# A change to a kernel

A Trainium2 kernel in Tile. Each change is traced through the code before it is run; then its result is given, and at the end why.

## The kernel

This version passes the check below. Parts that the changes do not touch are left out, as marked.

~~~python
import math
from contextlib import ExitStack
import concourse.bass as bass
import concourse.tile as tile
from concourse import mybir
from concourse.masks import make_identity
from concourse._compat import with_exitstack
F32 = mybir.dt.float32
AF = mybir.ActivationFunctionType
ALU = mybir.AluOpType
AX = mybir.AxisListType
PSUM = bass.MemoryType.PSUM
P = 128
# ... lines 14 to 16 left out
TAPS = 9
FB = 512
EPS = 1e-5
# ... lines 20 to 45 left out
):
    count = _fast(tc, x, norm_w, norm_b, qkv_wt, qkv_b, proj_wt, proj_b,
                  w1, alpha1, gamma1, beta1, w2, alpha2, gamma2, beta2, out, ctx)
    with tc.If(count > 0):
# ... lines 50 to 60 left out
def _fast_body(ctx, tc, x, norm_w, norm_b, qkv_wt, qkv_b, proj_wt, proj_b,
               w1, alpha1, gamma1, beta1, w2, alpha2, gamma2, beta2, out, cnt):
    nc = tc.nc
    B, C, H, W = x.shape
    assert C == P and W == 64
    N = H * W
    RB = FB // W
    NB = N // FB
    NK = N // P
    KB = FB // P
    SCALE = D ** -0.5
    PW = W + 2
    const = ctx.enter_context(tc.tile_pool(name="const", bufs=1))
    small = ctx.enter_context(tc.tile_pool(name="small", bufs=2))
    def column(v, name):
        t = const.tile([P, 1], F32, name=name)
        nc.gpsimd.dma_start(out=t, in_=v.rearrange("(c o) -> c o", o=1))
        return t
    gavg = const.tile([P, P], F32, name="gavg")
    nc.gpsimd.memset(gavg, 1.0 / GROUP)
    g3 = gavg.rearrange("p (g i) -> p g i", i=GROUP)
    nc.gpsimd.affine_select(out=g3, in_=g3, compare_op=ALU.is_ge, fill=0.0, base=0,
                            pattern=[[-GROUP, P // GROUP], [0, GROUP]], channel_multiplier=1)
    nc.gpsimd.affine_select(out=g3, in_=g3, compare_op=ALU.is_ge, fill=0.0, base=GROUP - 1,
# ... lines 85 to 92 stand in the diff
    nc.gpsimd.memset(worst, 0.0)
    nw, nb = column(norm_w, "nw"), column(norm_b, "nb")
    wqkv = const.tile([P, 3 * P], F32, name="wqkv")
    nc.gpsimd.dma_start(out=wqkv, in_=qkv_wt)
    bkq = const.tile([P, 2], F32, name="bkq")
    nc.gpsimd.dma_start(out=bkq[:, 0:1], in_=qkv_b[P : 2 * P].rearrange("(c o) -> c o", o=1))
    nc.gpsimd.dma_start(out=bkq[:, 1:2], in_=qkv_b[0:P].rearrange("(c o) -> c o", o=1))
    bv = const.tile([P, P], F32, name="bv")
    nc.gpsimd.dma_start(out=bv, in_=qkv_b[2 * P : 3 * P].partition_broadcast(P))
    wp = const.tile([P, P], F32, name="wp")
    nc.gpsimd.dma_start(out=wp, in_=proj_wt)
    bp = column(proj_b, "bp")
    bn = [(column(gamma1, "gamma1"), column(beta1, "beta1")),
          (column(gamma2, "gamma2"), column(beta2, "beta2"))]
    def rsqrt_eps(var, name):
        r = small.tile([P, 1], F32, name=name, tag="rs")
        nc.vector.tensor_scalar(r, var, EPS, None, ALU.add)
        nc.gpsimd.tensor_tensor(r, r, mhalf, ALU.pow)
        return r
    dram = ctx.enter_context(tc.tile_pool(name="dram", bufs=1, space=bass.MemoryType.DRAM))
    wq = [const.tile([P, TAPS, P], F32R, name="wq0")]
    wqd = dram.tile([P, TAPS, P], F32, name="wqd")
    alpha_s = []
    gfac = 1.0 / math.sqrt(float(P * P * TAPS) * QP)
    def quant_tasks(pool):
        tasks = []
        for i, (w, alpha) in enumerate(((w1, alpha1), (w2, alpha2))):
            al = const.tile([P, 1], F32, name=f"al{i}")
            nc.gpsimd.dma_start(out=al, in_=alpha.partition_broadcast(P))
            t = {n: const.tile([P, 1], F32, name=f"{n}{i}")
                 for n in ("ag", "a_s", "a_c", "a_h", "a_l", "inv", "ninv")}
            alpha_s.append(t["a_s"])
            def scalars(al=al, t=t):
                nc.vector.tensor_scalar(t["ag"], al, gfac, None, ALU.mult)
                nc.vector.tensor_tensor(t["a_s"], al, t["ag"], ALU.subtract)
                nc.vector.tensor_tensor(t["a_s"], t["ag"], t["a_s"], ALU.add)
                nc.vector.tensor_scalar(t["a_c"], t["a_s"], 4097.0, None, ALU.mult)
                nc.vector.tensor_tensor(t["a_h"], t["a_c"], t["a_s"], ALU.subtract)
                nc.vector.tensor_tensor(t["a_h"], t["a_c"], t["a_h"], ALU.subtract)
                nc.vector.tensor_tensor(t["a_l"], t["a_s"], t["a_h"], ALU.subtract)
                nc.vector.reciprocal(t["inv"], t["a_s"])
                nc.vector.tensor_scalar(t["ninv"], t["inv"], -1.0, None, ALU.mult)
                yield
            tasks.append(scalars)
            for c in range(3):
                def taps(i=i, c=c, w=w, t=t):
# ... lines 139 to 142 left out
                    yield
                    nc.vector.tensor_scalar(q0, wr, t["inv"], -8.0, ALU.mult, ALU.max)
                    nc.vector.tensor_scalar(q0, q0, 8.0, None, ALU.min)
                    nc.vector.tensor_scalar(qh, q0, SPLIT, None, ALU.add)
                    yield
                    nc.vector.tensor_scalar(qh, qh, SPLIT, None, ALU.subtract)
                    nc.vector.tensor_tensor(ql, q0, qh, ALU.subtract)
                    nc.vector.scalar_tensor_tensor(wr, qh, t["a_h"], wr, ALU.mult, ALU.subtract)
                    yield
                    nc.vector.scalar_tensor_tensor(wr, qh, t["a_l"], wr, ALU.mult, ALU.add)
                    nc.vector.scalar_tensor_tensor(wr, ql, t["a_h"], wr, ALU.mult, ALU.add)
                    nc.vector.scalar_tensor_tensor(wr, ql, t["a_l"], wr, ALU.mult, ALU.add)
                    yield
                    nc.vector.scalar_tensor_tensor(q0, wr, t["ninv"], q0, ALU.mult, ALU.add)
                    nc.vector.tensor_scalar(q0, q0, QN, QP, ALU.max, ALU.min)
                    nc.vector.tensor_scalar(q0, q0, ROUND, None, ALU.add)
                    cs = slice(3 * c, 3 * c + 3)
                    if i == 0:
                        nc.vector.tensor_scalar(wq[0][:, cs, :], q0, ROUND, None, ALU.subtract)
# ... lines 162 to 167 stand in the diff
    pss = ctx.enter_context(tc.tile_pool(name="pss", bufs=3, space=PSUM))
    psa = ctx.enter_context(tc.tile_pool(name="psa", bufs=2, space=PSUM))
    y0 = [dram.tile([P, N], F32, name=f"y0_{b}") for b in range(B)]
    BR = 2 * RB
    KW = (BR + 2) * PW
    att = ExitStack()
    vpool = att.enter_context(tc.tile_pool(name="vpool", bufs=NB + 1))
    qpool = att.enter_context(tc.tile_pool(name="qpool", bufs=2))
    stage = att.enter_context(tc.tile_pool(name="stage", bufs=1))
# ... lines 177 to 179 left out
    sums = att.enter_context(tc.tile_pool(name="sums", bufs=2))
# ... lines 181 to 183 left out
    def f32(t):
        return t.bitcast(F32)
    def x_chunk(b, j):
        return x[b].rearrange("c h w -> c (h w)")[:, j * FB : (j + 1) * FB]
    def load_x(b, j):
        t = xpool.tile([P, FB], F32, name=f"x{b}_{j}", tag="x")
        nc.sync.dma_start(out=t, in_=x_chunk(b, j))
        return t
    norm = {}
    def norm_parts(b, st):
        mv = small.tile([P, 2], F32, name=f"mv{b}", tag="mv")
        mean = small.tile([P, 1], F32, name=f"mean{b}", tag="mean")
        dv = small.tile([P, 1], F32, name=f"dv{b}", tag="dv")
        gm = {}
        def zero():
            nc.vector.bn_aggr(mv, st.rearrange("p j s -> p (j s)"))
        def one():
# ... lines 201 to 210 stand in the diff
        def four():
            r = rsqrt_eps(gm[1][:, 0:1], f"gr{b}")
# ... lines 213 to 220 stand in the diff
            nc.vector.tensor_copy(cb, c.to_broadcast([P, P]))
            norm[b] = [wn, c, cb]
        def five():
            wn, c, cb = norm[b]
# ... lines 225 to 240 stand in the diff
            nc.tensor.matmul(out[cs, :], w[:, cs], x, start=True, stop=True)
    def project_parts(b, j, xin, start=False):
        for u, n, shape in ((kd, "kd", [2, P, FB]), (qd, "qd", [2, P, FB]), (vd, "vd", [P, FB])):
            if (b, j) not in u:
# ... lines 245 to 251 stand in the diff
        def staged(n, what):
            if start:
                t = ppool.tile([P, HEADS, FB], F32, name=f"{what}st{b}_{j}", tag="p")[:, :n, :]
            else:
                tag = "kq"[j % 2] if what == "q" and b == 0 else what
                t = stage.tile([P, n, FB], F32, name=f"{what}st{b}_{j}", tag=tag)
            return t
        halves = [slice(i * FB // 2, (i + 1) * FB // 2) for i in range(2)]
        def mm(what, o, i):
            if i == 0:
                ps[what] = bank(what)
            cs = halves[i]
            banded(ps[what][:, cs], norm[b][0][:, o : o + P], xin()[:, cs])
        def parts(what, o, dst):
            t = staged(2, what)
            bias = norm[b][1][:, o : o + 1]
            hi, lo = (t[:, i, :].bitcast(F32R) for i in range(2))
            nc.scalar.activation(hi, ps[what], AF.Identity, bias=bias)
            nc.vector.scalar_tensor_tensor(lo, ps[what], bias, t[:, 0, :], ALU.add, ALU.subtract)
            if start and j == 0:
                direct(what, t)
            else:
                (nc.sync if start else nc.gpsimd).dma_start(out=dst[b, j].rearrange("s p n -> p s n"), in_=t)
        def mmv(i):
            if i == 0:
                ps["v"] = bank("v")
            for i in range(i * KB // 2, (i + 1) * KB // 2):
                banded(ps["v"][:, i * P : (i + 1) * P], xin()[:, i * P : (i + 1) * P],
                       norm[b][0][:, 2 * P : 3 * P])
        def evac_v():
            if b == 0:
                v = vs[b, j] = vpool.tile([P, KB, P], F32, name=f"v{b}_{j}", tag="v")
# ... lines 284 to 286 left out
            nc.vector.tensor_tensor(v.rearrange("p (i f) -> p i f", f=P),
                                    ps["v"].rearrange("p (i f) -> p i f", f=P),
                                    norm[b][2].unsqueeze(1).to_broadcast([P, KB, P]), ALU.add)
            if b > 0:
                nc.gpsimd.dma_start(out=vd[b, j], in_=v)
        return dict(k=(lambda: mm("k", P, 0), lambda: mm("k", P, 1), lambda: parts("k", 0, kd)),
                    q=(lambda: mm("q", 0, 0), lambda: mm("q", 0, 1), lambda: parts("q", 1, qd)),
                    v=(lambda: mmv(0), lambda: mmv(1), evac_v))
    def k_tile(b, j):
        ks[b, j] = stack_tile(f"k{b}_{j}")[:, : 2 * FB].rearrange("p (g n) -> p g n", n=FB)
        return ks[b, j]
    def q_tile(b, j):
        qs[b, j] = qpool.tile([P, 2, 2, FB], F32R, name=f"q{b}_{j}", tag="q")
# ... lines 300 to 311 stand in the diff
                    eng.dma_start(out=f32(u)[s * D : (s + 1) * D, g, :, :], in_=src)
    def load_k(b, j):
        k = k_tile(b, j)
        for s in range(4):
            i, part = divmod(s, 2)
            src = kd[b, j][part].rearrange("(g i d) n -> i d g n", i=2, d=D)
            nc.sync.dma_start(out=f32(k)[s * D : (s + 1) * D, :, :], in_=src[i])
    def load_v(b, j):
        v = vs[b, j] = vpool.tile([P, KB, P], F32, name=f"v{b}_{j}", tag="v")
        nc.sync.dma_start(out=v.rearrange("p i f -> p (i f)"), in_=vd[b, j])
    def load_q(b, j):
        q = q_tile(b, j)
        src = qd[b, j].rearrange("s (g i d) n -> i g d s n", i=2, d=D)
        for s in range(4):
            for g in range(2):
# ... lines 327 to 336 stand in the diff
        b, qb = blocks[n]
        q, k = qs[b, qb], ks[b, kt // KB]
        c0 = (kt % KB) * P
        if half == 0:
            pts[step] = ppool.tile([P, HEADS, FB], F32, name=f"p{n}_{kt}", tag="p")
        s = pss.tile([P, 2, FB], F32, name=f"s{n}_{kt}_{half}", tag="s")
        for part in range(2):
            for i in range(2):
                r = slice(64 * i, 64 * (i + 1))
                nc.tensor.matmul(s[:, i, :], k[r, half, c0 : c0 + P], q[r, half, part, :],
                                 start=(part == 0), stop=(part == 1))
        nc.scalar.activation(pts[step][:, 2 * half : 2 * half + 2, :], s, AF.Exp, scale=SCALE)
    def weights(step, half):
        n, kt = divmod(step, NK)
        v = vs[blocks[n][0], kt // KB]
        pt = pts[step]
        if kt == 0 and half == 0:
            acc[n] = psa.tile([P, FB], F32, name=f"acc{n}", tag="a")
        cs = slice(half * FB // 2, (half + 1) * FB // 2)
        for h in range(HEADS):
            nc.tensor.matmul(acc[n][h * D : (h + 1) * D, cs], v[:, kt % KB, h * D : (h + 1) * D],
                             pt[:, h, cs], start=(kt == 0 and half == 0),
# ... lines 359 to 366 stand in the diff
                nc.gpsimd.dma_start(out=msum[n], in_=pt, accum_op=ALU.add)
        elif kt == 1:
            rsum[n] = sums.tile([P, HEADS, FB], F32, name=f"r{n}", tag="r")
            nc.vector.tensor_tensor(rsum[n], pts[step - 1], pt, ALU.add)
        elif kt > 1:
            nc.vector.tensor_tensor(rsum[n], rsum[n], pt, ALU.add)
    def finish_parts(n):
        b, qb = blocks[n]
# ... lines 375 to 377 left out
        def copy():
            nc.scalar.copy(av, acc[n])
        def total(r, first, end, cs=slice(0, FB)):
            if "l" not in t:
                t["l"] = psa.tile([P, FB], F32, name=f"l{n}", tag="a")
            for h in range(HEADS):
                nc.tensor.matmul(t["l"][h * D : (h + 1) * D, cs], ones, r[:, h, cs],
                                 start=first, stop=end)
        def merge():
            nc.gpsimd.dma_start(out=rsum[n], in_=msum[n], accum_op=ALU.add)
        def evacuate():
            t["ls"] = stage.tile([P, FB], F32, name=f"ls{n}", tag="ls")
            nc.scalar.copy(t["ls"], t["l"])
        def sums(i):
            total(rsum[n], True, True, slice(i * FB // 2, (i + 1) * FB // 2))
            if i == 1:
                evacuate()
        def sums_at_once():
            total(msum[n], True, False)
            total(rsum[n], False, True)
            evacuate()
            for j in range(4):
# ... lines 400 to 405 stand in the diff
                nc.vector.tensor_tensor(worst[:, 0:1], worst[:, 0:1], m, ALU.add)
        def spread():
            t["lq"] = rpool.tile([P, FB // D], F32, name=f"lq{n}", tag="lq")
            nc.sync.dma_start(out=t["lq"], in_=t["ls"][0:P:D, :])
        def invert():
            t["rq"] = rpool.tile([P, FB // D], F32, name=f"rq{n}", tag="rq")
# ... lines 412 to 416 left out
        def gather():
            nc.sync.dma_start(out=rc, in_=t["rd"].unsqueeze(1).to_broadcast([HEADS, D, FB]))
        def weigh():
            nc.vector.tensor_tensor(av, av, rc, ALU.mult)
        def residual():
            t["x"] = load_x(b, qb)
        def project():
            t["o"] = psa.tile([P, FB], F32, name=f"po{n}", tag="a")
            banded(t["o"], wp, av)
# ... lines 426 to 432 stand in the diff
    def border(t, g):
        nc.gpsimd.memset(f32(t)[:, :, 0:1], 0.0)
        nc.gpsimd.memset(f32(t)[:, :, W + 1 : W + 2], 0.0)
        r0, r1 = g * BR - 1, g * BR + BR + 1
        if r0 < 0:
            nc.gpsimd.memset(f32(t)[:, 0, 1 : 1 + W], 0.0)
        if r1 > H:
            nc.gpsimd.memset(f32(t)[:, BR + 1, 1 : 1 + W], 0.0)
        lo, hi = max(r0, 0), min(r1, H)
        return f32(t)[:, lo - r0 : hi - r0, 1 : 1 + W], lo, hi
    def split(t, name):
        hi, lo = band_tile(f"hi{name}"), band_tile(f"lo{name}")
        nc.vector.tensor_copy(hi, f32(t))
        nc.vector.tensor_tensor(lo, f32(t), f32(hi), ALU.subtract)
        return hi, lo
    raw, ready = {}, {}
    def load_band(b, g):
        raw[b, g] = t = band_tile(f"t0_{b}_{g}")
        inner, lo, hi = border(t, g)
        nc.sync.dma_start(out=inner, in_=y0[b].rearrange("p (h w) -> p h w", w=W)[:, lo:hi, :])
    def split_band(b, g):
        ready[0, b, g] = split(raw[b, g], f"0_{b}_{g}")
    halves = [ppool.tile([P, HEADS, FB], F32, name=f"xh{i}", tag="p") for i in range(2)]
# ... lines 456 to 466 stand in the diff
        load_k(b, j)
        load_v(b, j)
    for what, j in (("k", 0), ("q", 0), ("k", 1), ("v", 0), ("k", 2), ("v", 1), ("k", 3), ("v", 2),
# ... lines 470 to 475 stand in the diff
    def fetch(b, j):
        xin[b, j] = load_x(b, j)
    def schedule(n, before):
        b, qb = blocks[n]
        todo = []
        ends = [p for p in range(2 * NK - 2) if (2 * n * NK + p) % 3 == 2]
        two = b + 1 < B and qb in ((3, 4, 5) if b == 0 else (2, 3))
        def at_half(p, f):
            todo.append((p, f))
        def add(kt, f):
            todo.append((2 * kt + 1, f))
        def visit(i, first, second, evacuate=None, split=True):
            at_half(ends[i], first)
            e = ends[i + 1 if split else i]
            at_half(e, second)
            if evacuate:
                at_half(e + 1, evacuate)
            return e
        if before:
            add(1, before["merge"])
            e = visit(5 if two else 4 if n == 1 else 6, lambda: before["sums"](0), lambda: before["sums"](1),
                      split=not two and n != 1)
            at_half(e + 2, before["spread"])
            at_half(e + 6, before["invert"])
            at_half(e + 8, before["gather"])
            at_half(e + 12, before["residual"])
            at_half(ends[18] - 4, before["weigh"])
            at_half(ends[18], before["project"])
            at_half(ends[18] + 2, before["store"])
        if n + 1 < len(blocks):
            add(24 if n == 0 else 14, lambda: load_q(*blocks[n + 1]))
        if n == 0:
            for i, what, j in ((0, "k", 4), (2, "k", 5), (4, "v", 4), (6, "k", 6), (8, "v", 5),
                               (10, "k", 7), (12, "q", 1), (14, "v", 6), (16, "v", 7)):
                visit(i, *first_chunk(j, what, False), split=False)
                if what == "k":
                    at_half(ends[i] + 5, lambda j=j: load_k(0, j))
# ... lines 513 to 515 left out
        if n == 1:
            for i, j in zip((0, 2, 8, 10, 12, 14), range(2, NB)):
                if j > 3:
                    at_half(ends[i - 3], lambda j=j: fetch(0, j))
                visit(i, *project_parts(0, j, lambda j=j: xin[0, j])["q"], split=False)
        qn = qb if b else qb - 1
        if b + 1 < B:
            if qn == 1:
                st = small.tile([P, NB, 6], F32, name=f"st{b + 1}", tag="st")
                for j in range(NB):
                    add(3 * j // 2, lambda j=j: fetch(b + 1, j))
                    add(3 * j // 2 + 3, lambda j=j: nc.vector.bn_stats(st[:, j, :], xin[b + 1, j]))
                late[b] = norm_parts(b + 1, st)
                add(15, late[b][0])
                for i in (0, 1):
# ... lines 531 to 538 stand in the diff
                chunks = {1: (), 2: (0, 1), 3: (2, 3), 4: (4,), 5: (5,), 6: (6,), 7: (7,)}
            for i, j in enumerate(chunks.get(qb, ())):
                p = project_parts(b + 1, j, lambda j=j: xin[b + 1, j])
                if not two:
                    for what, i in dict(k=1, q=10, v=13).items():
                        visit(i, *p[what])
                    continue
                for what, e in (dict(k=2, q=7, v=9) if i == 0 else dict(k=11, q=13, v=15)).items():
                    visit(e, *p[what], split=False)
                if i == 1:
                    add(8, lambda j=j: fetch(b + 1, j))
            if qn > 0 and qb + 1 in chunks:
                add(22, lambda j=chunks[qb + 1][0]: fetch(b + 1, j))
            if qb == NB - 1:
                for j in range(NB - 1):
# ... lines 554 to 567 stand in the diff
    at = {"pair": 0, "half": 0}
    todo, parts = [], {}
    def side(p):
        while todo and todo[0][0] <= p:
            todo.pop(0)[1]()
    def run_scores(count):
        for _ in range(min(count, 2 * steps - at["pair"])):
            scores(at["pair"])
            at["pair"] += 1
    def run_weights(count):
        for _ in range(min(count, 2 * steps - at["half"])):
            n, p = divmod(at["half"], 2 * NK)
# ... lines 580 to 584 left out
            if p == 2 * NK - 3:
                parts[n] = finish_parts(n)
            if p == 2 * NK - 1:
                parts[n]["copy"]()
            else:
                side(p)
    run_scores(3)
    while at["half"] < 2 * steps:
        run_scores(3)
        run_weights(3)
# ... lines 595 to 654 stand in the diff
        bad = small.tile([P, 1], F32, name="bad")
        nc.vector.tensor_scalar(bad, big, LIMIT, None, ALU.is_gt)
        nbad = psa.tile([P, FB], F32, name="nbad", tag="a")
        nc.tensor.matmul(nbad[0:1, 0:1], bad, ones[:, 0:1], start=True, stop=True)
        nc.vector.tensor_copy(cnt, nbad[0:1, 0:1])
    def first(m):
        if m == 5:
            count_bad()
        if m == 6:
            nc.vector.tensor_copy(wq[1], raw_w)
        if m + 3 < len(bandlist):
            load_band(*bandlist[m + 3])
        if m + 2 < len(bandlist) and m > 0:
            split_band(*bandlist[m + 2])
    a1, c1 = layer(0, first, early)
    def relu_rows(b, g, t, r0, r1):
        inner, lo, hi = t["inner"]
        a, e = max(r0 + g * BR - 1, lo), min(r1 + g * BR - 1, hi)
        nc.scalar.activation(inner[:, a - lo : e - lo, :],
                             cv[b].rearrange("p (h w) -> p h w", w=W)[:, a:e, :], AF.Relu,
                             bias=c1, scale=a1)
        nc.vector.tensor_copy(t["hi"][:, r0:r1, :], f32(t["t"])[:, r0:r1, :])
        nc.vector.tensor_tensor(t["lo"][:, r0:r1, :], f32(t["t"])[:, r0:r1, :],
                                f32(t["hi"])[:, r0:r1, :], ALU.subtract)
    def relu_band(b, g, pieces=((0, BR + 2),)):
        t = {n: band_tile(f"{n}1_{b}_{g}") for n in ("t", "hi", "lo")}
        t["inner"] = border(t["t"], g)
# ... lines 682 to 688 stand in the diff
    def load_res(b, i):
        if b < B - 1:
            t = mid.tile([P, HN], F32, name=f"res{b}_{i}")
        else:
            t = f32(stack_tile(f"res{b}_{i}"))[:, :HN]
        res[b, i] = t
        nc.sync.dma_start(out=t, in_=y0[b][:, i * HN : (i + 1) * HN])
    def second(m):
        if m + 2 < len(bandlist):
            relu_band(*bandlist[m + 2])
        if m < 4 * B - 4:
            load_res(m // 4, m % 4)
    a2, c2 = layer(1, second, [])
    for i in range(4):
# ... lines 703 to 713 stand in the diff
    tc: tile.TileContext,
    x: bass.AP,
    norm_w: bass.AP,
    norm_b: bass.AP,
    qkv_wt: bass.AP,
    qkv_b: bass.AP,
# ... lines 720 to 730 left out
):
    nc = tc.nc
    B, C, H, W = x.shape
    assert C == P and W == 64
    N = H * W
    RB = FB // W
    NB = N // FB
    NK = N // P
    SCALE = D ** -0.5
    const = ctx.enter_context(tc.tile_pool(name="const", bufs=1))
    small = ctx.enter_context(tc.tile_pool(name="small", bufs=2))
    xp = [const.tile([P, H + 2, W + 2], F32, name=f"xp{b}") for b in range(B)]
    def rows(t, r, n):
        return t[:, 1 + r : 1 + r + n, 1 : 1 + W]
    def zero_border(eng, t):
        eng.memset(t[:, 0, :], 0.0)
        eng.memset(t[:, H + 1, :], 0.0)
        eng.memset(t[:, 1 : H + 1, 0:1], 0.0)
        eng.memset(t[:, 1 : H + 1, W + 1 : W + 2], 0.0)
    Q = H // 4
    for b in range(B):
        for j in range(4):
            eng = nc.sync if b or j % 2 == 0 else nc.scalar
            eng.dma_start(out=rows(xp[b], j * Q, Q), in_=x[b, :, j * Q : (j + 1) * Q, :])
    def column(v, name):
        t = const.tile([P, 1], F32, name=name)
        nc.gpsimd.dma_start(out=t, in_=v.rearrange("(c o) -> c o", o=1))
        return t
    ident = const.tile([P, P], F32, name="ident")
    make_identity(nc, ident)
    gavg = const.tile([P, P], F32, name="gavg")
    nc.gpsimd.memset(gavg, 1.0 / GROUP)
    g3 = gavg.rearrange("p (g i) -> p g i", i=GROUP)
# ... lines 764 to 767 left out
    mhalf = const.tile([P, 1], F32, name="mhalf")
    nc.gpsimd.memset(mhalf, -0.5)
    wqk = const.tile([P, 2, 2, 2, 64], F32, name="wqk")
    nc.gpsimd.memset(wqk, 0.0)
    bqk = const.tile([P, 2, 2], F32, name="bqk")
# ... lines 773 to 787 left out
    wv = const.tile([P, P], F32, name="wv")
    nc.gpsimd.dma_start(out=wv, in_=qkv_wt[:, 2 * P : 3 * P])
    bv = const.tile([P, P], F32, name="bv")
    nc.gpsimd.dma_start(out=bv, in_=qkv_b[2 * P : 3 * P].partition_broadcast(P))
    wp = const.tile([P, P], F32, name="wp")
    nc.gpsimd.dma_start(out=wp, in_=proj_wt)
    nw, nb, bp = column(norm_w, "nw"), column(norm_b, "nb"), column(proj_b, "bp")
    bn = [(column(gamma1, "gamma1"), column(beta1, "beta1")),
          (column(gamma2, "gamma2"), column(beta2, "beta2"))]
    for b in range(B):
        zero_border(nc.gpsimd, xp[b])
    def rsqrt_eps(var, name):
        r = small.tile([P, 1], F32, name=name, tag="rs")
        nc.vector.tensor_scalar(r, var, EPS, None, ALU.add)
        nc.gpsimd.tensor_tensor(r, r, mhalf, ALU.pow)
        return r
    wq = [const.tile([P, TAPS, P], F32, name=f"wq{i}") for i in range(2)]
    gfac = 1.0 / math.sqrt(float(P * P * TAPS) * QP)
    with tc.tile_pool(name="quant", bufs=1) as qp:
        for i, (w, alpha) in enumerate(((w1, alpha1), (w2, alpha2))):
            wr = qp.tile([P, TAPS, P], F32, name=f"wr{i}", tag="wr", bufs=2)
            nc.scalar.dma_start(out=wr, in_=w)
            al = small.tile([P, 1], F32, name=f"al{i}")
            nc.gpsimd.dma_start(out=al, in_=alpha.partition_broadcast(P))
            ag = small.tile([P, 1], F32, name=f"ag{i}")
            nc.vector.tensor_scalar(ag, al, gfac, None, ALU.mult)
            a_s = small.tile([P, 1], F32, name=f"a_s{i}")
            nc.vector.tensor_tensor(a_s, al, ag, ALU.subtract)
            nc.vector.tensor_tensor(a_s, ag, a_s, ALU.add)
            a_c = small.tile([P, 1], F32, name=f"a_c{i}")
            nc.vector.tensor_scalar(a_c, a_s, 4097.0, None, ALU.mult)
            a_h = small.tile([P, 1], F32, name=f"a_h{i}")
# ... lines 820 to 843 left out
    with ExitStack() as att:
        big = att.enter_context(tc.tile_pool(name="big", bufs=1))
        pex = att.enter_context(tc.tile_pool(name="pex", bufs=2))
        ps1 = att.enter_context(tc.tile_pool(name="ps1", bufs=1, space=PSUM))
        ps2 = att.enter_context(tc.tile_pool(name="ps2", bufs=2, space=PSUM))
        psa = att.enter_context(tc.tile_pool(name="psa", bufs=2, space=PSUM))
# ... lines 850 to 852 left out
        def group_norm(b):
            st = small.tile([P, NB, 6], F32, name=f"st{b}", tag="st")
            for j in range(NB):
                nc.vector.bn_stats(st[:, j, :], rows(xp[b], j * RB, RB))
            mv = small.tile([P, 2], F32, name=f"mv{b}", tag="mv")
            nc.vector.bn_aggr(mv, st.rearrange("p j s -> p (j s)"))
            gm = psa.tile([P, FB], F32, name=f"gm{b}", tag="acc")
            nc.tensor.matmul(gm[:, 0:1], gavg, mv[:, 0:1], start=True, stop=True)
            mean = small.tile([P, 1], F32, name=f"mean{b}", tag="mean")
            nc.vector.tensor_copy(mean, gm[:, 0:1])
            dv = small.tile([P, 1], F32, name=f"dv{b}", tag="dv")
# ... lines 864 to 871 left out
            c = small.tile([P, 1], F32, name=f"gc{b}", tag="gc")
# ... lines 873 to 881 left out
        def project_qk(b, pr):
            for t in range(2):
                dst = big.tile([P, N], F32, name=f"qk{t}_{b}_{pr}", tag=f"qk{t}{pr}")
                qk[b, pr, t] = dst
                for j in range(NB // 2):
                    ps = ps2.tile([P, 2, FB], F32, name=f"pqk{b}_{pr}_{t}_{j}", tag="s2")
# ... lines 888 to 900 left out
        def project_v(b):
            for g in range(NK // 4):
                ps = psa.tile([P, 4, P], F32, name=f"pv{b}_{g}", tag="acc")
                for i in range(4):
                    kt = 4 * g + i
# ... lines 906 to 916 left out
        def max_step(blk, s):
            b, qb, pr = blk
# ... lines 919 to 922 left out
            if kb == 0:
                maxima["part"] = small.tile([P, 2, NB], F32, name=f"mx{b}_{qb}_{pr}_{i}", tag="mx")
            mx = maxima["part"]
            ps = ps1.tile([P, 2, FB], F32, name=f"s1_{b}_{qb}_{pr}_{s}", tag="s1")
# ... lines 927 to 948 left out
        def exp_step(blk, kt):
            b, qb, pr = blk
            q, k = qk[b, pr, 0], qk[b, pr, 1]
            ps = ps2.tile([P, 2, FB], F32, name=f"s2_{b}_{qb}_{pr}_{kt}", tag="s2")
# ... lines 953 to 971 left out
        def finish(blk, acc):
            b, qb, pr = blk
            if pr == 0:
                attn[b, qb] = pex.tile([P, FB], F32, name=f"at{b}_{qb}", tag="at")
# ... lines 976 to 979 left out
            def normalize(h, j):
                cs = slice(j * P, (j + 1) * P)
# ... lines 982 to 985 left out
            def project():
                ps = psa.tile([P, FB], F32, name=f"po{b}_{qb}", tag="acc")
# ... lines 988 to 995 left out
        blocks = [(b, qb, pr) for b in range(B) for qb in range(NB) for pr in range(2)]
# ... lines 997 to 1003 left out
        for n, blk in enumerate(blocks):
# ... lines 1005 to 1010 left out
            last, done = None, 0
            for kt in range(NK):
# ... lines 1013 to 1018 left out
                last = pt
# ... lines 1020 to 1028 left out
    mid = ctx.enter_context(tc.tile_pool(name="mid", bufs=1))
    outs = ctx.enter_context(tc.tile_pool(name="outs", bufs=3))
    psc = ctx.enter_context(tc.tile_pool(name="psc", bufs=6, space=PSUM))
# ... lines 1032 to 1034 left out
    def conv(b, j, src, w):
        ps = psc.tile([P, RB, W], F32, name="cv", tag="cv")
        for tap in range(TAPS):
            kh, kw = divmod(tap, 3)
            nc.tensor.matmul(ps, w[:, tap, :], src[:, j * RB + kh : j * RB + kh + RB, kw : kw + W],
                             start=(tap == 0), stop=(tap == TAPS - 1))
        return ps
    def batch_norm(i, st):
        mv = small.tile([P, 2], F32, name=f"bmv{i}", tag="mv")
        nc.vector.bn_aggr(mv, st.rearrange("p j s -> p (j s)"))
        r = rsqrt_eps(mv[:, 1:2], f"br{i}")
        a = small.tile([P, 1], F32, name=f"ba{i}", tag="ga")
        nc.vector.tensor_tensor(a, r, bn[i][0], ALU.mult)
        c = small.tile([P, 1], F32, name=f"bc{i}", tag="gc")
        nc.vector.tensor_tensor(c, mv[:, 0:1], a, ALU.mult)
        nc.vector.tensor_tensor(c, bn[i][1], c, ALU.subtract)
        return a, c
    st = mid.tile([P, B * NB, 6], F32, name="st1")
    for b in range(B):
        for j in range(NB):
            ps = conv(b, j, xp[b], wq[0])
            dst = rows(hp[b], j * RB, RB)
# ... lines 1057 to 1063 left out
    st = mid.tile([P, B * NB, 6], F32, name="st2")
    for b in range(B):
        for j in range(NB):
            ps = conv(b, j, hp[b], wq[1])
            dst = hp[b][:, j * RB : (j + 1) * RB, 0:W]
# ... lines 1069 to 1094 left out
        elif name in ("L1_conv_w1", "L1_conv_w2"):
# ... lines 1096 to 1107 left out
~~~

## The check

Each version is built for the chip and then run in the instruction-level simulator with its race detector on. The run must end, and the outputs must be finite and agree with the reference within bounds. A version can fail by a data race, a semaphore race, a deadlock, NaN or inf, wrong values, a read of memory that it has not written, or a refusal by the build. The simulator fills memory that was never written with NaN and refuses most reads of bytes that still belong to an earlier tile. Tile gives a tile its slot at its first write; tiles of one tag take their slots in the order in which the code first writes them, while other ready work may be reordered; a deadlock over slots is found when the kernel is built.

## Change 1, to the kernel above

~~~diff
--- before.py
+++ after.py
@@ -85,8 +85,6 @@
                             pattern=[[GROUP, P // GROUP], [0, GROUP]], channel_multiplier=-1)
     mhalf = const.tile([P, 1], F32, name="mhalf")
     nc.gpsimd.memset(mhalf, -0.5)
-    warm = const.tile([P, 1], F32, name="warm")
-    nc.scalar.activation(warm, mhalf, AF.Exp)
     ones = const.tile([P, D], F32, name="ones")
     nc.gpsimd.memset(ones, 1.0)
     worst = const.tile([P, FB // D], F32, name="worst")
@@ -162,6 +160,7 @@
                     else:
                         nc.vector.tensor_scalar(ql, q0, ROUND, None, ALU.subtract)
                         nc.gpsimd.dma_start(out=wqd[:, cs, :], in_=ql)
+                    yield
                 tasks.append(taps)
         return tasks
     kpool = ctx.enter_context(tc.tile_pool(name="kpool", bufs=NB + 1))
@@ -201,10 +200,9 @@
             gm[0] = psa.tile([P, FB], F32, name=f"gm{b}", tag="a")
             nc.tensor.matmul(gm[0][:, 0:1], gavg, mv[:, 0:1], start=True, stop=True)
         def two():
+            nc.vector.tensor_tensor(dv, mv[:, 0:1], gm[0][:, 0:1], ALU.subtract)
+            nc.vector.scalar_tensor_tensor(dv, dv, dv, mv[:, 1:2], ALU.mult, ALU.add)
             nc.vector.tensor_copy(mean, gm[0][:, 0:1])
-            nc.vector.tensor_tensor(dv, mv[:, 0:1], mean, ALU.subtract)
-            nc.vector.tensor_tensor(dv, dv, dv, ALU.mult)
-            nc.vector.tensor_tensor(dv, dv, mv[:, 1:2], ALU.add)
         def three():
             gm[1] = psa.tile([P, FB], F32, name=f"gv{b}", tag="a")
             nc.tensor.matmul(gm[1][:, 0:1], gavg, dv, start=True, stop=True)
@@ -213,8 +211,7 @@
             a = small.tile([P, 1], F32, name=f"ga{b}", tag="ga")
             nc.vector.tensor_tensor(a, r, nw, ALU.mult)
             c = small.tile([P, 1], F32, name=f"gc{b}", tag="gc")
-            nc.vector.tensor_tensor(c, mean, a, ALU.mult)
-            nc.vector.tensor_tensor(c, nb, c, ALU.subtract)
+            nc.vector.scalar_tensor_tensor(c, mean, a, nb, ALU.mult, ALU.subtract)
             wn = wpool.tile([P, 3 * P], F32, name=f"wn{b}", tag="wn")
             nc.vector.tensor_scalar(wn, wqkv, a, None, ALU.mult)
             cb = wpool.tile([P, P], F32, name=f"cb{b}", tag="cb")
@@ -225,16 +222,25 @@
             gm[2] = psa.tile([P, FB], F32, name=f"gb{b}", tag="a")
             nc.tensor.matmul(gm[2][:, 0:1], wqkv[:, P : 2 * P], c, start=True, stop=True)
             nc.tensor.matmul(gm[2][:, 1:2], wqkv[:, 0:P], c, start=True, stop=True)
-            nc.tensor.matmul(gm[2][:, P : 2 * P], cb, wqkv[:, 2 * P : 3 * P], start=True, stop=True)
         def six():
             b2 = wpool.tile([P, 2], F32, name=f"b2_{b}", tag="b2")
-            nc.vector.tensor_tensor(b2, gm[2][:, 0:2], bkq, ALU.add)
+            nc.vector.tensor_tensor(b2, bkq, gm[2][:, 0:2], ALU.subtract)
+            norm[b][1] = b2
+        def five_v():
+            gm[3] = psa.tile([P, FB], F32, name=f"gw{b}", tag="a")
+            nc.tensor.matmul(gm[3][:, 0:P], norm[b][2], wqkv[:, 2 * P : 3 * P],
+                             start=True, stop=True)
+        def six_v():
             bvn = wpool.tile([P, P], F32, name=f"bvn{b}", tag="bvn")
-            nc.vector.tensor_tensor(bvn, gm[2][:, P : 2 * P], bv, ALU.add)
-            norm[b] = norm[b][0], b2, bvn
-        return zero, one, two, three, four, five, six
+            nc.vector.tensor_tensor(bvn, bv, gm[3][:, 0:P], ALU.subtract)
+            norm[b][2] = bvn
+        return zero, one, two, three, four, five, six, five_v, six_v
     kd, qd, vd = {}, {}, {}
     qs, ks, vs = {}, {}, {}
+    def keep_warm(count):
+        t = psa.tile([P, FB], F32, name=f"idle{count}", tag="a")
+        for _ in range(count):
+            nc.tensor.matmul(t[:, 0:P], gavg, gavg, start=True, stop=True)
     def banded(out, w, x):
         for c in range(HEADS):
             cs = slice(c * D, (c + 1) * D)
@@ -245,7 +251,7 @@
                 u[b, j] = dram.tile(shape, F32, name=f"{n}{b}_{j}")
         ps = {}
         def bank(what):
-            if start:
+            if start and what != "v":
                 t = pss.tile([P, 2, FB], F32, name=f"p{what}{b}_{j}", tag="s")
                 return t[:, 0, :]
             return psa.tile([P, FB], F32, name=f"p{what}{b}_{j}", tag="a")
@@ -300,12 +306,13 @@
         return qs[b, j]
     def direct(what, t):
         u = k_tile(0, 0) if what == "k" else q_tile(0, 0)
+        engines = (nc.sync, nc.gpsimd) if what == "k" else (nc.scalar, nc.sync, nc.gpsimd)
         for g in range(2):
-            for s in range(4):
+            for c, s in enumerate((0, 2, 1, 3)):
                 i, part = divmod(s, 2)
                 h = 2 * g + i
                 src = t[h * D : (h + 1) * D, :, :]
-                eng = (nc.sync, nc.gpsimd)[s % 2]
+                eng = engines[(4 * g + c) % len(engines)]
                 if what == "k":
                     eng.dma_start(out=f32(u)[s * D : (s + 1) * D, g, :], in_=src[:, part, :])
                 else:
@@ -327,10 +334,7 @@
                 nc.sync.dma_start(out=f32(q)[s * D : (s + 1) * D, g, :, :], in_=src[s // 2, g])
     blocks = [(b, qb) for b in range(B) for qb in range(NB)]
     pts, acc, rsum, msum = {}, {}, {}, {}
-    MOVED, MOVED_LAST = (4, 9, 14, 19, 24, 28), (3, 7, 11, 15, 19, 23, 27)
-    def moved(n):
-        b, qb = blocks[n]
-        return MOVED_LAST if b == B - 1 and 0 < qb < NB - 1 else MOVED
+    MOVED = (4, 9, 14, 19, 24, 28)
     def scores(pair):
         step, half = divmod(pair, 2)
         n, kt = divmod(step, NK)
@@ -359,8 +363,8 @@
                              stop=(kt == NK - 1 and half == 1))
         if half == 0:
             return
-        if kt in moved(n):
-            if kt == moved(n)[0]:
+        if kt in MOVED:
+            if kt == MOVED[0]:
                 msum[n] = rpool.tile([P, HEADS, FB], F32, name=f"rm{n}", tag="rm")
                 nc.gpsimd.dma_start(out=msum[n], in_=pt)
             else:
@@ -400,6 +404,7 @@
                 cs = slice(j * P, (j + 1) * P)
                 nc.vector.reciprocal(rc[:, cs], t["ls"][:, cs])
             weigh()
+        def bounds():
             most = [small.tile([P, 1], F32, name=f"most{i}") for i in range(2)]
             for u, m in zip((t["ls"], rc), most):
                 nc.vector.tensor_reduce(m, u, AX.X, ALU.max)
@@ -426,7 +431,8 @@
         def store():
             nc.vector.scalar_tensor_tensor(t["x"], t["o"], bp, t["x"], ALU.add, ALU.add)
             nc.gpsimd.dma_start(out=y0[b][:, qb * FB : (qb + 1) * FB], in_=t["x"])
-        return dict(copy=copy, merge=merge, sums=sums, sums_at_once=sums_at_once, spread=spread, invert=invert, gather=gather,
+        return dict(copy=copy, merge=merge, sums=sums, sums_at_once=sums_at_once, bounds=bounds,
+                    spread=spread, invert=invert, gather=gather,
                     weigh=weigh, residual=residual, project=project, store=store)
     def band_tile(name):
         return stack_tile(name).rearrange("p (r w) -> p r w", w=PW)
@@ -456,11 +462,22 @@
     for j in range(NB):
         eng = (nc.sync, nc.scalar)[j % 2]
         eng.dma_start(out=halves[j // 4][:, j % 4, :], in_=x_chunk(0, j))
+    table = const.tile([P, 1], F32, name="table")
+    nc.scalar.activation(table, mhalf, AF.Exp)
+    keep_warm(26)
     st = small.tile([P, NB, 6], F32, name="st0", tag="st")
     for j in range(NB):
         nc.vector.bn_stats(st[:, j, :], halves[j // 4][:, j % 4, :])
-    for f in norm_parts(0, st):
-        f()
+    zero, one, two, three, four, five, six, five_v, six_v = norm_parts(0, st)
+    zero()
+    one()
+    keep_warm(3)
+    two()
+    three()
+    keep_warm(6)
+    four()
+    five()
+    six()
     def first_chunk(j, what, start):
         return project_parts(0, j, lambda: halves[j // 4][:, j % 4, :], start)[what]
     def load_kv(b, j):
@@ -470,6 +487,9 @@
                     ("v", 3)):
         for f in first_chunk(j, what, True):
             f()
+        if what == "q":
+            five_v()
+            six_v()
         if what == "v" and j < 3:
             load_k(0, j + 1)
     late, xin = {}, {}
@@ -531,8 +551,10 @@
                     at_half(ends[13 + 2 * i], late[b][1 + 2 * i])
                     at_half(ends[13 + 2 * i] + 3, late[b][2 + 2 * i])
             if qn == 2:
-                at_half(ends[0], late[b][5])
-                at_half(ends[0] + 1, late[b][6])
+                at_half(ends[1], late[b][5])
+                at_half(ends[1] + 1, late[b][6])
+                at_half(ends[1] + 1, late[b][7])
+                at_half(ends[1] + 4, late[b][8])
             if b == 0:
                 chunks = {2: (), 3: (0, 1), 4: (2, 3), 5: (4, 5), 6: (6,), 7: (7,)}
             else:
@@ -554,14 +576,18 @@
                     add(4 * j + 1, lambda j=j: load_kv(b + 1, j))
         if b > 0 and qb == 0:
             add(1, lambda: load_kv(b, NB - 1))
-        if b == B - 1 and 0 < qb < NB - 1:
-            for kt in range(1, NK - 1, 5):
+        if b == B - 1 and qb < NB - 1:
+            for kt in (1, 10, 20):
                 add(kt, lambda: next(pieces, None))
+        elif 0 < b and qb == 0:
+            for kt in (1, 10, 15, 20, 25) + ((29,) if b == 1 else ()):
+                add(kt, lambda: next(pieces))
         if n == len(blocks) - 1:
             add(5, lambda: load_band(0, 0))
             add(13, lambda: split_band(0, 0))
             add(17, lambda: load_band(0, 1))
             add(24, lambda: split_band(0, 1))
+            add(27, lambda: load_band(0, 2))
         return sorted(todo, key=lambda t: t[0])
     pieces = (piece for task in quant_tasks(stage) for piece in task())
     steps = len(blocks) * NK
@@ -595,60 +621,80 @@
     bandlist = [(b, g) for b in range(B) for g in range(H // BR)]
     def conv(parts, ps, j, w):
         hi, lo = parts
+        r0 = j * RB
         n = 0
         for part in (hi, lo):
             for tap in range(TAPS):
                 kh, kw = divmod(tap, 3)
-                nc.tensor.matmul(ps[:, j, :].rearrange("p (r w) -> p r w", w=W), w[:, tap, :],
-                                 part[:, j * RB + kh : j * RB + kh + RB, kw : kw + W],
+                nc.tensor.matmul(ps.rearrange("p (r w) -> p r w", w=W), w[:, tap, :],
+                                 part[:, r0 + kh : r0 + kh + RB, kw : kw + W],
                                  start=(n == 0), stop=(n == 2 * TAPS - 1))
                 n += 1
     def conv_tile(i, b, g):
         return pss.tile([P, 2, FB], F32, name=f"c{i}_{b}_{g}", tag="s")
     early = [conv_tile(0, *bandlist[m]) for m in range(2)]
     last = parts[len(blocks) - 1]
-    conv(ready[0, 0, 0], early[0], 0, wq[0])
+    conv(ready[0, 0, 0], early[0][:, 0, :], 0, wq[0])
     last["residual"]()
-    conv(ready[0, 0, 0], early[0], 1, wq[0])
+    conv(ready[0, 0, 0], early[0][:, 1, :], 1, wq[0])
+    split_band(*bandlist[2])
     last["sums_at_once"]()
-    load_band(*bandlist[2])
-    conv(ready[0, 0, 1], early[1], 0, wq[0])
-    conv(ready[0, 0, 1], early[1], 1, wq[0])
+    conv(ready[0, 0, 1], early[1][:, 0, :], 0, wq[0])
+    conv(ready[0, 0, 1], early[1][:, 1, :], 1, wq[0])
     last["project"]()
     last["store"]()
-    split_band(*bandlist[2])
+    last["bounds"]()
     att.close()
     mid = ctx.enter_context(tc.tile_pool(name="mid", bufs=1))
     cv = [mid.tile([P, N], F32, name=f"cv{b}") for b in range(B)]
     raw_w = mid.tile([P, TAPS, P], F32, name="raw_w")
     wq.append(mid.tile([P, TAPS, P], F32R, name="wq1"))
     nc.sync.dma_start(out=raw_w, in_=wqd)
+    a_q, a_g, a_n = ([small.tile([P, 1], F32, name=f"{n}{i}") for i in range(2)]
+                     for n in ("aq", "ag_", "an"))
+    for i in range(2):
+        nc.vector.tensor_tensor(a_q[i], alpha_s[i], alpha_s[i], ALU.mult)
+        nc.vector.tensor_tensor(a_g[i], alpha_s[i], bn[i][0], ALU.mult)
+        nc.vector.tensor_scalar(a_n[i], a_g[i], -1.0, None, ALU.mult)
     def batch_norm(i, st):
         mv = small.tile([P, 2], F32, name=f"bmv{i}", tag="mv")
-        nc.vector.bn_aggr(mv, st.rearrange("p j s -> p (j s)"))
-        v = small.tile([P, 1], F32, name=f"bv{i}", tag="dv")
-        nc.vector.tensor_scalar(v, mv[:, 1:2], alpha_s[i], alpha_s[i], ALU.mult, ALU.mult)
-        r = rsqrt_eps(v, f"br{i}")
+        nc.vector.bn_aggr(mv, st)
+        r = small.tile([P, 1], F32, name=f"br{i}", tag="rs")
+        nc.vector.tensor_scalar(r, mv[:, 1:2], a_q[i], EPS, ALU.mult, ALU.add)
+        nc.gpsimd.tensor_tensor(r, r, mhalf, ALU.pow)
+        na = small.tile([P, 1], F32, name=f"bn{i}", tag="dv")
+        nc.vector.tensor_tensor(na, r, a_n[i], ALU.mult)
+        c = small.tile([P, 1], F32, name=f"bc{i}", tag="gc")
+        nc.vector.scalar_tensor_tensor(c, mv[:, 0:1], na, bn[i][1], ALU.mult, ALU.add)
         a = small.tile([P, 1], F32, name=f"ba{i}", tag="ga")
-        nc.vector.tensor_scalar(a, r, alpha_s[i], bn[i][0], ALU.mult, ALU.mult)
-        c = small.tile([P, 1], F32, name=f"bc{i}", tag="gc")
-        nc.vector.tensor_tensor(c, mv[:, 0:1], a, ALU.mult)
-        nc.vector.tensor_tensor(c, bn[i][1], c, ALU.subtract)
+        nc.vector.tensor_tensor(a, r, a_g[i], ALU.mult)
         return a, c
     def layer(i, prepare, done):
         st = mid.tile([P, B * NB, 6], F32, name=f"st{i}")
-        for m, (b, g) in enumerate(bandlist):
+        end = mid.tile([P, 15], F32, name=f"end{i}")
+        nc.gpsimd.memset(end[:, 0:1], float((B * NB - 2) * FB))
+        for m, (b, g) in enumerate(bandlist[:-1]):
             ps = done[m] if m < len(done) else conv_tile(i, b, g)
             for j in range(2):
                 if m >= len(done):
-                    conv(ready[i, b, g], ps, j, wq[i])
+                    conv(ready[i, b, g], ps[:, j, :], j, wq[i])
             prepare(m)
             for j in range(2):
                 c = 2 * g + j
-                dst = cv[b][:, c * FB : (c + 1) * FB]
                 nc.vector.bn_stats(st[:, b * NB + c, :], ps[:, j, :])
-                nc.scalar.copy(dst, ps[:, j, :])
-        return batch_norm(i, st)
+                nc.scalar.copy(cv[b][:, c * FB : (c + 1) * FB], ps[:, j, :])
+        nc.vector.bn_aggr(end[:, 1:3], st.rearrange("p j s -> p (j s)")[:, : 6 * B * NB - 12])
+        nc.vector.tensor_scalar(end[:, 2:3], end[:, 2:3], float((B * NB - 2) * FB), None, ALU.mult)
+        b, g = bandlist[-1]
+        for j in range(2):
+            ps = psa.tile([P, FB], F32, name=f"c{i}_last{j}", tag="a")
+            conv(ready[i, b, g], ps, j, wq[i])
+            c = 2 * g + j
+            nc.vector.bn_stats(end[:, 3 + 6 * j : 9 + 6 * j], ps)
+            nc.scalar.copy(cv[b][:, c * FB : (c + 1) * FB], ps)
+        prepare(len(bandlist) - 1)
+        keep_warm(10)
+        return batch_norm(i, end)
     def count_bad():
         big = small.tile([P, 1], F32, name="big")
         nc.vector.tensor_reduce(big, worst, AX.X, ALU.max)
@@ -682,7 +728,19 @@
         for r0, r1 in pieces:
             relu_rows(b, g, t, r0, r1)
         ready[1, b, g] = t["hi"], t["lo"]
-    relu_band(*bandlist[0], pieces=((0, RB + 2), (RB + 2, BR + 2)))
+    b0, g0 = bandlist[0]
+    t = {n: band_tile(f"{n}1_{b0}_{g0}") for n in ("t", "hi", "lo")}
+    t["inner"] = border(t["t"], g0)
+    hi_inner, lo_row, hi_row = border(t["hi"], g0)
+    for r0, r1 in ((0, RB + 2), (RB + 2, BR + 2)):
+        a, e = max(r0 + g0 * BR - 1, lo_row), min(r1 + g0 * BR - 1, hi_row)
+        for dst in (hi_inner.bitcast(F32R), t["inner"][0]):
+            nc.scalar.activation(dst[:, a - lo_row : e - lo_row, :],
+                                 cv[b0].rearrange("p (h w) -> p h w", w=W)[:, a:e, :], AF.Relu,
+                                 bias=c1, scale=a1)
+        nc.vector.tensor_tensor(t["lo"][:, r0:r1, :], f32(t["t"])[:, r0:r1, :],
+                                f32(t["hi"])[:, r0:r1, :], ALU.subtract)
+    ready[1, b0, g0] = t["hi"], t["lo"]
     relu_band(*bandlist[1])
     HN = N // 4
     res = {}
@@ -703,11 +761,14 @@
         load_res(B - 1, i)
     for b in range(B):
         for j in range(4):
-            y = res[b, j]
-            cs = slice(j * HN, (j + 1) * HN)
-            nc.vector.scalar_tensor_tensor(y, cv[b][:, cs], a2, y, ALU.mult, ALU.add)
-            nc.scalar.activation(y, y, AF.Relu, bias=c2)
-            nc.sync.dma_start(out=out[b].rearrange("c h w -> c (h w)")[:, cs], in_=y)
+            for p in range(2 if b == j == 0 else 1):
+                n = HN // 2 if b == j == 0 else HN
+                y = res[b, j][:, p * n : (p + 1) * n]
+                cs = slice(j * HN + p * n, j * HN + (p + 1) * n)
+                nc.vector.scalar_tensor_tensor(y, cv[b][:, cs], a2, y, ALU.mult, ALU.add)
+                nc.scalar.activation(y, y, AF.Relu, bias=c2)
+                eng = nc.sync if j % 2 == 0 else nc.scalar
+                eng.dma_start(out=out[b].rearrange("c h w -> c (h w)")[:, cs], in_=y)
 @with_exitstack
 def _general(
     ctx: ExitStack,
~~~

### Trace

**Step 1. The diff, hunk by hunk.**
- `warm` goes; `table` in `const` comes later.
- `taps` gets a final `yield`.
- `two()` reads `gm[0]` in PSUM directly; `four()` negates `c`.
- `five`/`six` are split, adding `five_v`, `six_v`, `gm[3]` (psa, tag "a") and `keep_warm`.
- The starting `v` bank moves from pss to psa.
- `direct` spreads its DMAs over three queues.
- `MOVED_LAST` goes; `bounds` is cut out of `sums_at_once`.
- The prologue is written out; `five_v`/`six_v` follow the first q.
- Late norm parts move to `ends[1]`; quant pieces are rescheduled; `load_band(0, 2)` moves earlier.
- `conv` takes a 2-D bank; `batch_norm` uses `a_q`, `a_g`, `a_n`; `layer` gets `end` [P,15] and psa banks for the last band.
- Band 0 of layer 1 writes `hi` by ScalarE; the output loop is split.

**Step 2. Signs in the norm.** Now c = mean·a − nb, the negative of the old one. `gm[2]` is W·c, and `tensor_tensor(b2, bkq, gm[2][:, 0:2], ALU.subtract)` gives bkq + W·(nb − mean·a). `bvn = bv - gm[3]` does the same for v. In `two()`, dv = mv0 − gm, then dv·dv + mv1: unchanged. Each VectorE operation has only one PSUM tensor input, as the Trainium skill's PSUM page requires.

**Step 3. Who reads `norm[b]` when?** `norm[b] = [wn, c, cb]` is a list. `five` unpacks c before `six` replaces index 1. `five_v` reads index 2 while it is still `cb`. In the prologue the order is k0, q0, `five_v`, `six_v`, k1, v0; `evac_v` for v0 looks up `norm[b][2]` after `six_v`. The bias `norm[b][1]` is set by `six()` before k0. Closed.

**Step 4. The psa slots in the prologue.** There are two slots: idle26, gm0, idle3, gm1, idle6, gm2, gm3, pv0. idle3 takes the slot that gm0 does not hold, gm1 comes after `two()`, and gm2 after `four()`. Idle tiles have no reader, so they end with their last matmul. `keep_warm` reads `gavg`, already written. No cycle.

**Step 5. The psa slots in the steady state.** acc[n] holds one. At `ends[1]` gm2 is written; at `ends[1]+1` `six` reads it and `five_v` writes gm3; `six_v` reads gm3 at `ends[1]+4`. The first chunk visit has e=2, and `ends` is spaced by 3, so pk is first written at `ends[1]+3`, before `six_v` in the code. Does pk wait for a slot for ever? `six_v` needs only gm3, `bv` and a wpool slot, none of which comes from pk. It is ready work that may go before pk, and it frees the slot. The k evacuation at `ends[2]+1` has the same key as `six_v`, and the stable sort puts `six_v` first. A stall, not a cycle.

**Step 6. Count of quant pieces.** `taps` yields 5 times as printed, and `scalars` once: 16 per weight, 32 in all. Calls: the last batch has qb 0..6 times 3 = 21. Middle batches give 6 for b=1 and 5 for each other. B is not printed; with B=4 that is 6+5+21 = 32 exactly. The last `next` stops at the new final yield, after the last DMA into `wqd`. The bare `next(pieces)` runs at most 11 times, so no StopIteration. With B=2 only 21 would run and `wqd` would stay unwritten. The `b == 1` clause inside the middle-batch branch only makes sense for B≥3, and the exact match favours 4.

**Step 7. Do quant tiles clash with stage tags?** Their tile lines are left out. b=1 at qb=0 runs scalars plus one whole `taps`; b=2 at qb=0 one whole `taps`. For b>0, `chunks` begins at qb=2, so no k/q staging tile comes between the pieces of a task. The other 21 are 5+1+15 in the last batch, which projects nothing. Even shared tags would see complete lifetimes. kt=29 means p=59, below 62.

**Step 8. `MOVED` and `bounds`.** kt=4 starts `msum` and 28 ends it; kt=1 starts `rsum`. `bounds` reads `t["ls"]` and `rc` after `store` and before `att.close()`; `project` and `store` write neither. `worst` is filled before `count_bad` at m=5.

**Step 9. kpool, 9 slots.** In the last block at kt=13: k3..k7, raw0, hi0, lo0 make 8. At 24: k6, k7, hi0, lo0, raw1, hi1, lo1 make 7. At 27 raw2 fits. `split_band` of band 2 gives hi and lo for three bands plus raw2 at most, 7. Band (0,2) reads y0 of batch 0, written long before. Band 0 and 1 of layer 1 take 6.

**Step 10. `end` and the last band.** Columns: 0 count, 1:3 mean and variance, 3:9 and 9:15 two bn_stats results. With B=4 the count is 30·512 = 15360; bands 0..14 fill st indices 0..29, and `[: 180]` covers exactly these. Variance times count makes the third field a sum of squares, matching a (count, mean, count·variance) triple. The layout and weighting of bn_aggr rest on the instruction; the Trainium skill does not say. 15 is five triples. `ready` for band 15 is made at m=13 in both layers, and `prepare(15)` does nothing.

**Step 11. `batch_norm`.** var·α²+EPS, a = r·α·γ, c = mean·(−r·α·γ)+β: same as before. `alpha_s` is filled by both `scalars` pieces. Six [P,1] tags are small growth.

**Step 12. Band 0 of layer 1.** g0=0: pass one has a=0, e=9, filling tile rows 1..9; `lo` covers rows 0..9. Pass two has a=9, e=17, filling rows 10..17. Columns 0 and 65 and row 0 are zeroed in both `t` and `hi` by `border`, so `lo` is zero there. The activation writes F32R through a bitcast, as `parts` does. The pad zeros of `hi` are written as F32 into an F32R operand; a builder rule against that is not shown, and this stays a small risk.

**Step 13. Output and `direct`.** For b=j=0, n=512 columns twice; otherwise n=1024. All columns are covered once. `direct` visits s in order 0,2,1,3, all four per g; SP, ACT and Pool may all issue plain DMAs.

**Step 14. Weighing.** No fault is established. The riskiest new access is gm3 held across the first write of pk; `at_half(ends[1] + 4, late[b][8])` depends on nothing from pk, which closes it. Remaining doubt lies with bn_aggr on unequal counts, the F32 zeros in `hi`, and the unprinted B. The forecast is a pass.

Verdict before the run: it passes the check (chance of passing: 80 in 100).

### Result

The version passed the check. It also gave the right result on a Trainium2 chip.

## Why change 1 passed

A near version deadlocked:

~~~text
DeadlockException: Deadlock detected!
Tile kst2_0_8909 (needed by I-8910, InstActivation from kernel.py::274) is waiting for a slot of tag 'k' of pool 'stage' (bufs=1); all of that tag's slots are held by tk01_7930.
Tile s10_8_1_8957 (needed by I-8958, InstMatmult from kernel.py::349) is waiting for a slot of tag 's' of pool 'pss' (bufs=3); all of that tag's slots are held by s10_7_0_8924, s10_7_1_8930, s10_8_0_8937.
If the tiles on a line above must be live at the same time, raise bufs= for their tag or give some of them another tag.
  line 1163, in kernel: with _tile.TileContext(nc) as tc:
~~~

From that version to this one:

~~~diff
--- before.py
+++ after.py
@@ -161,4 +161,5 @@
                         nc.vector.tensor_scalar(ql, q0, ROUND, None, ALU.subtract)
                         nc.gpsimd.dma_start(out=wqd[:, cs, :], in_=ql)
+                    yield
                 tasks.append(taps)
         return tasks
~~~

The delicate place is the pacing of the quantization pieces. At least one of their work tiles shares a bufs=1 tag of `stage` with the projection staging tiles: the message shows `tk01` holding tag 'k'. The tile lines of `taps` are left out.

With the final `yield`, each `taps` takes five calls and `scalars` one. At b=1, qb=0 the kts `(1, 10, 15, 20, 25)` plus `(29,)` make six calls: `scalars` and the whole of the first `taps`. Batch 2's qb=0 makes five, one whole `taps`. No task is then open when `chunks` starts staging at qb=2.

Without that `yield`, the sixth call finishes the first task and runs on to the first yield of the next, whose tiles are, by their name, `tk01`. Its later accesses come only at batch 2's qb=0. Block 10 is b=1, qb=2; there `parts` needs `kst2_0` under tag 'k' for its `InstActivation`. That staging comes earlier in the code than the accesses that would free `tk01`, and the message shows that the wait never ends. What keeps those accesses from going first lies in lines not printed. The `pss` line, `s10_8_1` waiting behind three score tiles, is likely the jam downstream.

The message gives the deciding rule: where all of a tag's slots are held, one must be released before its next tile can be written. Tile found this at build, so nothing reached a chip.

The trace in hindsight. Step 7 decided it, resting on step 6's count: 6 calls are `scalars` plus one `taps`, 5 are one `taps`, and 6+5+21 = 32 = 2·(1+3·5). 

Step 14 ranked gm3 as the riskiest access, while the near version broke at the task boundary that step 7 had closed. Step 7 allowed for shared tags without seeing them, and the message now confirms one, 'k'. Step 6 inferred B=4 from the exact count; `kst2_0` shows at least three batches.

The passing check settles the doubts of steps 10 and 12: unequal counts in bn_aggr and F32 zeros in `hi` are accepted. The right result on the chip says the same for the chip.

To carry over. When generator pieces are called a fixed number of times between uses of shared single-slot tags, count the yields per task, the last one included, and check that no call runs on into the next task's tiles before other tiles of that tag are written.
